# A change to a kernel

A Trainium2 kernel in raw Bass for eight cores. Each change is traced through the code before it is run; then its result is given, and at the end why.

## The inputs

From the reference program:

~~~python
kernel_name = 'mk_seq_postln_d1_jaxref_1024_5d4c30'
~~~

The reference program's inputs, by name, type and shape, before any split over the cores:

~~~text
L0_attn_hidden_states: float32 [16, 2048, 1024]
L0_attn_ln1_g: float32 [1024]
L0_attn_ln1_b: float32 [1024]
L0_attn_wq: float32 [1024, 1024]
L0_attn_bq: float32 [1024]
L0_attn_wk: float32 [1024, 1024]
L0_attn_bk: float32 [1024]
L0_attn_wv: float32 [1024, 1024]
L0_attn_bv: float32 [1024]
L0_attn_wproj: float32 [1024, 1024]
L0_attn_bproj: float32 [1024]
L0_attn_ln2_g: float32 [1024]
L0_attn_ln2_b: float32 [1024]
L0_attn_w1: float32 [1024, 4096]
L0_attn_b1: float32 [4096]
L0_attn_w2: float32 [4096, 1024]
L0_attn_b2: float32 [1024]
L0_ffn_router_w: float32 [8, 1024]
L0_ffn_Wg: float32 [8, 2816, 1024]
L0_ffn_Wu: float32 [8, 2816, 1024]
L0_ffn_Wd: float32 [8, 1024, 2816]
~~~

## The kernel

This version passes the check below. Parts that the changes do not touch are left out, as marked.

~~~python
import numpy as np
import ml_dtypes
from contextlib import ExitStack
import concourse.bass as bass
import concourse.mybir as mybir
from concourse.bass_utils import run_bass_kernel_spmd
from concourse.bass import IndirectOffsetOnAxis
from concourse.alu_op_type import AluOpType as ALU
F32 = mybir.dt.float32
BF16 = mybir.dt.bfloat16
I32 = mybir.dt.int32
U32 = mybir.dt.uint32
AF = mybir.ActivationFunctionType
AX = mybir.AxisListType
HID = 1024
HD = 64
EPS = 1e-5
E_EXP = 8
I_MOE = 2816
I_FFN = 4096
KB = 1024
TB = 128
SKIP = float(1 << 22)
NW1, NW2 = 4, 2
NWC = NW1 + NW2
def windows_for(S):
    return [(max(0, i - 128), min(S, i + 384)) for i in range(0, S, 256)]
def alpha_table(S):
    wins = windows_for(S)
    nw = len(wins)
    al = np.arange(256, dtype=np.float64) / 255.0
    row = np.zeros(512 * nw, dtype=np.float64)
    for w, (start, end) in enumerate(wins):
        L = end - start
        ov = 0 if w == 0 else 256
# ... lines 36 to 43 left out
    row = np.concatenate([row[0:1024], row[512 * (nw - 1):]])
    out = np.broadcast_to(row.astype(np.float32), (128, 1536))
    return np.ascontiguousarray(out.astype(ml_dtypes.bfloat16))
def build_program(S=2048, NSEQ=2):
    nc = bass.Bass("TRN2", target_bir_lowering=False)
    NT = S // 128
    NFB = NSEQ * S // 512
    wins = windows_for(S)
    NW = len(wins)
    NTOK = NSEQ * S
    NTA = NTOK // 128
    NBLK = 2 * NTOK // TB + E_EXP - 1
    INFO_ROWS = E_EXP * NTOK + NBLK * TB
# ... lines 57 to 62 left out
    wq = din("wq", [HID, HID], F32)
# ... lines 64 to 73 left out
    d_alpha = din("c_alpha", [128, 1536], BF16)
    d_sel = din("c_sel", [128, 32 * 128], BF16)
# ... lines 76 to 98 left out
    with ctx:
        base = (nc.sbuf_base + 31) // 32 * 32
        def place(name, shape, dtype, offset):
            return nc.alloc_sbuf_tensor_at(name, list(shape), dtype, offset=base + offset)
        def sem(name):
            return ctx.enter_context(nc.semaphore(name))
        PB = 200 * KB
        ident = place("ident", [128, 128], BF16, PB)
        ones = place("ones", [128, 128], BF16, PB + 256)
# ... lines 108 to 111 left out
        spot = {"at": PB + 960}
        def small(name, width, dtype):
            at = spot["at"]
            spot["at"] = at + (width * (2 if dtype is BF16 else 4) + 31) // 32 * 32
            return place(name, [128, width], dtype, at)
        c_ln1 = small("c_ln1", 16, F32)
        mx = small("mx", 48, F32)
        nm = [small(f"nm{b}", 128, BF16) for b in range(2)]
# ... lines 120 to 141 left out
        rowi = [small(f"rowi{b}", 8, I32) for b in range(2)]
        info_o = [small(f"info_o{b}", 32, I32) for b in range(2)]
        info_g = [small(f"info_g{b}", 4, I32) for b in range(4)]
# ... lines 145 to 158 left out
        same = small("same", 72, F32)
        wbs = small("wbs", 72, F32)
        wbd = small("wbd", 72, F32)
        vidx = small("vidx", 72, I32)
        W1 = 32 * KB
        xnT = place("xnT", [128, 8 * S], BF16, 0)
# ... lines 165 to 184 stand in the diff
        c_bproj = place("bproj", [128, HID], F32, W1 + 20 * KB)
        c_b2c = place("b2c", [128, HID], F32, W1 + 24 * KB)
        c_pb2 = place("pb2", [128, HID], F32, W1 + 28 * KB)
        xbA = [place(f"xbA{b}", [128, HID], F32, W1 + 32 * KB + b * 4 * KB) for b in range(2)]
        w1s = place("w1s", [128, 8 * I_FFN], BF16, 0)
        w2s = place("w2s", [128, 32 * HID], BF16, 64 * KB)
        h1T = place("h1T", [128, 32 * 512], BF16, 128 * KB)
        xn2T = place("xn2T", [128, 8 * 512], BF16, 160 * KB)
        xn2 = [place(f"xn2{b}", [128, HID], BF16, 168 * KB + b * 2 * KB) for b in range(2)]
        o_in = [place(f"o_in{b}", [128, HID], BF16, 172 * KB + b * 2 * KB) for b in range(4)]
        rt = [place(f"rt{b}", [128, HID], F32, 180 * KB + b * 4 * KB) for b in range(3)]
        x1b = [place(f"x1b{b}", [128, HID], BF16, 192 * KB + b * 2 * KB) for b in range(2)]
        x1T = [place(f"x1T{b}", [128, HID], BF16, 196 * KB + b * 2 * KB) for b in range(2)]
        wup = [place(f"wup{c}", [128, 11264], BF16, c * 22 * KB) for c in range(NW1)]
        wdn = [place(f"wdn{c}", [128, 11264], BF16, (88 + c * 22) * KB) for c in range(NW2)]
        xgt = [place(f"xgt{b}", [128, HID], BF16, 132 * KB + b * 2 * KB) for b in range(2)]
        xgT = [place(f"xgT{b}", [128, HID], BF16, 136 * KB + b * 2 * KB) for b in range(2)]
# ... lines 202 to 204 left out
        rg = [place(f"rg{b}", [128, HID], F32, 156 * KB + b * 4 * KB) for b in range(2)]
        outb = [place(f"outb{b}", [128, HID], F32, 164 * KB + b * 4 * KB) for b in range(2)]
        widx = place("widx", [128, NBLK * NWC], I32, 172 * KB)
# ... lines 208 to 210 left out
        pp = [ctx.enter_context(nc.psum_tensor(f"pp{i}", [128, 1024], F32)) for i in range(4)]
        psb = [pp[i // 2][:, 512 * (i % 2):512 * (i % 2) + 512] for i in range(8)]
        pbT = psb[7].bitcast(BF16)
        pbX = [psb[6].bitcast(BF16), pbT]
        pbL = psb[3].bitcast(BF16)
# ... lines 216 to 221 left out
        s_bv = sem("bv_in")
# ... lines 223 to 227 left out
        s_e0 = sem("ln1_transpose_out")
        s_w = [sem(f"w_in{b}") for b in range(2)]
        s_qkmm = sem("qkv_mm")
        s_qkev = sem("qk_out")
        s_vev = sem("v_out")
        s_mxm = sem("row_scores_mm")
        s_mxr = sem("row_max")
        s_nm = sem("row_max_tile")
        s_mtr = sem("row_max_transposed")
        s_mte = sem("row_max_out")
        s_ac = sem("att_const_in")
# ... lines 239 to 245 stand in the diff
        s_xu = [sem(f"xu_in{b}") for b in range(2)]
        s_pmm = sem("proj_mm")
        s_pev = sem("proj_out")
        s_pst = [sem(f"proj_stored{b}") for b in range(2)]
        s_w1 = [sem(f"w1_in{c}") for c in range(8)]
# ... lines 251 to 298 left out
        def stage_end(eng, who):
            n = stages["n"].get(who, 0) + 1
            stages["n"][who] = n
            eng.drain().then_inc(s_stage, 1)
            eng.wait_ge(s_stage, 5 * n)
# ... lines 304 to 316 stand in the diff
                                 (c_b1, d_b1), (c_tri, d_tri), (c_iota, d_iota), (c_ln2, d_ln2), (c_ln1, d_ln1)):
                    sp.dma_start(out=dst[:], in_=src).then_inc(s_const, 16)
            for tt in range(NT):
                n = s * NT + tt
# ... lines 321 to 331 stand in the diff
                b = n % 2
                v.wait_ge(*x_in(n))
                for h in range(2):
                    v.bn_stats(bst1[:, 6 * h:6 * h + 6], x0t[n % 3][:, 512 * h:512 * h + 512])
                v.drain()
                v.bn_aggr(mv1[b][:], bst1[:])
                v.drain()
                v.tensor_scalar(var1[b][:], mv1[b][:, 1:2], EPS, None, ALU.add).then_inc(s_var1, 1)
            def norm(tt):
                n = s * NT + tt
                b = n % 2
                v.wait_ge(s_rs1, n + 1)
                if n >= 2:
                    v.wait_ge(s_t0, n - 1)
                v.tensor_scalar(xn1[b][:], x0t[n % 3][:], mv1[b][:, 0:1], rs1[b][:],
                                ALU.subtract, ALU.mult).then_inc(s_xn1, 1)
# ... lines 348 to 354 stand in the diff
                    return
                for part in range(0 if j else 1, 3 if j < NKV - 1 else 2):
# ... lines 357 to 383 stand in the diff
                for b in range(2):
                    v.memset(nm[b][:], 0.0)
            stats(0)
            for tt in range(4):
# ... lines 388 to 394 stand in the diff
                    stats(4 * tb + 4 + i // 4)
                if tb < 3 and i % 4 == 2:
# ... lines 397 to 406 stand in the diff
                n = s * NT + tt
                a.wait_ge(s_t0, n + 1)
                for kk in range(8):
                    lo = S * kk + 128 * tt
                    i = a.activation(xnT[:, lo:lo + 128], pbL[:, 128 * kk:128 * kk + 128], AF.Identity,
                                     bias=c_ln1[:, 8 + kk:9 + kk], scale=c_ln1[:, kk:kk + 1])
                i.then_inc(s_e0, 1)
            def row_max_out(t):
                n = s * NT + t
                a.wait_ge(s_mtr, n + 1)
                a.activation(mT[:, 128 * t:128 * t + 128], pbL[:, 0:128], AF.Copy).then_inc(s_mte, 1)
            if s == 0:
                a.wait_ge(s_zero, 1)
                a.dma_start(out=info_hbm.rearrange("(p n) f -> p (n f)", p=128), in_=skipt[:]).then_inc(s_zst, 16)
# ... lines 421 to 423 left out
            for G in range(96):
                tb, i = G // 16, G % 16
                if G < 64:
                    dst, bias = (qT, c_bq) if i < 8 else (kT, c_bk)
                    j = i % 8
# ... lines 429 to 492 stand in the diff
            if s == 0:
                t.wait_ge(s_const, 16 * 9)
            for tt in range(4):
                ln1_rows(tt)
            for G in range(96):
                tb, i, pk = G // 16, G % 16, G % 3
                if i == 0 and tb < 4:
                    t.wait_ge(s_e0, s * NT + 4 * tb + 4)
                if G == 0:
                    t.wait_ge(s_w[0], 16 * (2 * s + 1))
                if G == 8:
                    t.wait_ge(s_w[1], 16 * (s + 1))
                if G == 64:
                    t.wait_ge(s_w[0], 16 * (2 * s + 2))
                if G >= 67:
# ... lines 508 to 516 stand in the diff
                        m = t.matmul(psb[pk], wb[:, 1024 * kk + 128 * j:1024 * kk + 128 * j + 128],
                                     xnT[:, S * kk + 512 * tb:S * kk + 512 * tb + 512],
                                     start=(kk == 0), stop=(kk == 7))
                    else:
                        tt, ob = (G - 64) // 2, G % 2
                        m = t.matmul(psb[pk], xnT[:, S * kk + 128 * tt:S * kk + 128 * tt + 128],
                                     wbuf[0][:, 1024 * kk + 512 * ob:1024 * kk + 512 * ob + 512],
# ... lines 524 to 537 stand in the diff
        tiles_to = np.concatenate([[0], np.cumsum([ktiles[w] for w, hp in units])]).astype(int).tolist()
        NS = tiles_to[-1]
        def sp_att(sp, s):
            pass
        w_up2, wub2, w_dn2, wdb2 = (w.rearrange("r (a c) -> (r a) c", c=512).rearrange("(q a) c -> q (a c)", a=4)
                                    for w in (w_up, wub_hbm, w_dn, wdb_hbm))
        NCU, NCD = E_EXP * NW1 * 11 // 2, E_EXP * NW2 * 11 // 2
        w12 = [(w1b_hbm.rearrange("r (a c) -> (r a) c", c=2048), w1.rearrange("r (a c) -> (r a) c", c=2048)),
# ... lines 546 to 553 stand in the diff
                g.wait_ge(s_cv[i % 4], 16 * (i // 4))
            if i < NCF:
                (dst, src), r = w12[i // 16], 128 * (i % 16)
            elif i < NCF + NCU:
                dst, src, r = wub2, w_up2, 128 * (i - NCF)
            else:
                dst, src, r = wdb2, w_dn2, 128 * (i - NCF - NCU)
            g.dma_start(out=dst[r:r + 128, :], in_=src[r:r + 128, :]).then_inc(s_cv[i % 4], 16)
        def pool_att(g, s):
            g.dma_start(out=wbufP[:].rearrange("p (kk o) -> p kk o", kk=8),
# ... lines 564 to 570 stand in the diff
                L, c0, n = end - start, S * hp + start, s * NS + tiles_to[u] + kt
                dst = pp[n % 2]
                if n >= 2:
                    t.wait_ge(s_ex, n - 1)
                for r in range(2):
                    k = 128 * (16 * (w % 2) + 2 * hp + r)
                    t.matmul(dst[:, 512 * r:512 * r + L], c_sel[64 * r:64 * r + 64, k:k + 128],
                             mT[64 * r:64 * r + 64, start:end], start=True, stop=False)
                for r in range(2):
# ... lines 580 to 585 stand in the diff
                L, n = end - start, s * NU + u
                if kt == 0 and n >= 2:
# ... lines 588 to 613 stand in the diff
                n = s * NU + u
                b = n % 2
                if step == 0:
# ... lines 617 to 624 stand in the diff
            for u, (w, hp) in enumerate(units):
                L, n = wins[w][1] - wins[w][0], s * NU + u
                for kt in range(ktiles[w]):
                    m = s * NS + tiles_to[u] + kt
                    if kt == 0 and n >= 2:
                        a.wait_ge(s_av, n - 1)
                    a.wait_ge(s_sc, m + 1)
                    a.activation(ex[n % 2][kt][:].rearrange("p (r q) -> p r q", r=2)[:, :, 0:L],
                                 pp[m % 2][:].rearrange("p (r q) -> p r q", r=2)[:, :, 0:L], AF.Exp,
# ... lines 634 to 645 stand in the diff
                v.wait_ge(s_wr, n + 1)
# ... lines 647 to 662 stand in the diff
            for tt in range(NT):
                b, n = tt % 2, s * NT + tt
                sp.wait_ge(s_pev, 2 * n + 2)
                sp.dma_start(out=base_hbm[128 * n:128 * n + 128, :], in_=base_t[b][:]).then_inc(s_pst[b], 16)
                sp.dma_start(out=o_hbm[128 * n:128 * n + 128, :], in_=o_bf[b][:]).then_inc(s_pst[b], 16)
            for b in range(2):
                sp.wait_ge(s_pst[b], 32 * (s + 1) * NT // 2)
        def act_proj(a, s):
            for tt in range(NT):
                if tt >= 2:
                    a.wait_ge(s_pev, s * 2 * NT + 2 * (tt - 1))
                a.dma_start(out=x0t2[tt % 2][:], in_=x[s, 128 * tt:128 * tt + 128, :]).then_inc(s_xu[tt % 2], 16)
        def dve_proj(v, s):
            v.wait_ge(s_pc, 32 * (s + 1))
            v.tensor_add(c_pb2[:], c_bproj[:], c_b2c[:])
# ... lines 678 to 685 stand in the diff
                    pk = (g + 1) % 2
                    lo, hi = 512 * ob, 512 * ob + 512
                    v.wait_ge(s_pmm, s * 2 * NT + g + 1)
                    if ob == 0 and s * NT + tt >= 2:
                        v.wait_ge(s_pst[b], 32 * (s * NT // 2 + tt // 2))
# ... lines 691 to 696 stand in the diff
                tt, ob, pk = g // 2, g % 2, (g + 1) % 2
                if g >= 2:
                    t.wait_ge(s_pev, s * 2 * NT + g - 1)
                for kk in range(8):
                    i = t.matmul(psb[pk][:], ctxT[:, S * kk + 128 * tt:S * kk + 128 * tt + 128],
                                 wbufP[:, 1024 * kk + 512 * ob:1024 * kk + 512 * ob + 512],
                                 start=(kk == 0), stop=(kk == 7))
                i.then_inc(s_pmm, 1)
        def sp_ffn(sp):
            def o_rows(k):
                for ti in range(4):
                    n = 4 * k + ti
                    if k:
                        sp.wait_ge(s_xn, n - 3)
                    sp.dma_start(out=o_in[ti][:], in_=o_hbm[128 * n:128 * n + 128, :]).then_inc(s_oin[ti], 16)
            def base_rows(n):
                if n >= 3:
                    sp.wait_ge(s_rst[n % 3], 16 * (n // 3))
                    sp.wait_ge(s_x1b, n - 2)
                sp.dma_start(out=rt[n % 3][:], in_=base_hbm[128 * n:128 * n + 128, :]).then_inc(s_bs[n % 3], 16)
# ... lines 717 to 719 left out
            for k in range(NFB):
                if k + 1 < NFB:
                    o_rows(k + 1)
                for ti in range(4):
                    n = 4 * k + ti
                    sp.wait_ge(s_x1, n + 1)
                    sp.dma_start(out=r_hbm[128 * n:128 * n + 128, :], in_=rt[n % 3][:]).then_inc(s_rst[n % 3], 16)
                    sp.wait_ge(s_x1b, n + 1)
                    sp.dma_start(out=xb_hbm[128 * n:128 * n + 128, :], in_=x1b[n % 2][:]).then_inc(s_xst[n % 2], 16)
                    if n + 3 < NTA:
                        base_rows(n + 3)
            for b in range(3):
                sp.wait_ge(s_rst[b], 16 * ((NTA + 2 - b) // 3))
            for b in range(2):
                sp.wait_ge(s_xst[b], 16 * NTA // 2)
        def act_ffn(a):
# ... lines 736 to 744 left out
            for k in range(NFB):
                for ii in range(32):
                    a.wait_ge(s_f1, 32 * k + ii + 1)
                    a.activation(h1T[:, 512 * ii:512 * ii + 512], psb[(40 * k + ii) % 4][:], AF.Gelu,
# ... lines 749 to 755 left out
        pbY = psb[6][:].bitcast(BF16)
        def pe_ffn(t):
            def ln2_rows(n):
# ... lines 759 to 761 left out
                for j in range(8):
                    i = t.transpose(pbT[:, 128 * j:128 * j + 128], xn2[n % 2][:, 128 * j:128 * j + 128], ident[:])
# ... lines 764 to 779 left out
            def rank(k):
# ... lines 781 to 784 left out
                t.matmul(psb[4][:, 32:64], ones[:], maskb[:], start=True, stop=True).then_inc(s_rk, 1)
# ... lines 786 to 829 left out
        def dve_ffn(v):
            def stats2(k):
# ... lines 832 to 839 left out
                v.tensor_scalar(var2[:], mv2[:].rearrange("p (t f) -> p t f", f=2)[:, :, 1], EPS, None,
                                ALU.add).then_inc(s_var2, 1)
            def norm2(n):
# ... lines 843 to 846 left out
                v.tensor_scalar(xn2[n % 2][:], o_in[ti][:], mv2[:, 2 * ti:2 * ti + 1], rs2[:, ti:ti + 1],
                                ALU.subtract, ALU.mult).then_inc(s_xn, 1)
# ... lines 849 to 855 left out
            def ffn_out(k, gi):
# ... lines 857 to 861 left out
                v.tensor_tensor(ap, psb[(40 * k + 32 + gi) % 4][:], ap, ALU.add).then_inc(s_f2ev, 1)
                v.drain()
                v.bn_stats(bst[:, 6 * h:6 * h + 6], ap)
            def ln3(n):
# ... lines 866 to 869 left out
                v.tensor_scalar(var_e[b][:], mv[b][:, 1:2], EPS, None, ALU.add).then_inc(s_var3, 1)
                v.wait_ge(s_rs3, n + 1)
                v.tensor_scalar(rt[n % 3][:], rt[n % 3][:], mv[b][:, 0:1], rst[b][:],
                                ALU.subtract, ALU.mult).then_inc(s_x1, 1)
# ... lines 874 to 882 left out
            def route(k):
# ... lines 884 to 889 left out
                v.tensor_copy(lg4[:], psb[5][:, 0:32]).then_inc(s_lgc, 1)
# ... lines 891 to 908 left out
                v.tensor_tensor(maskb[:].rearrange("p (t e) -> p t e", t=4), ohv[:, :, 0, :], ohv[:, :, 1, :],
                                ALU.add).then_inc(s_rmk, 1)
# ... lines 911 to 923 left out
                for ti in range(4):
                    dst = bases[:, 8 * ti + 8:8 * ti + 16] if ti < 3 else base8[:]
# ... lines 926 to 1048 left out
        def pool_moe(g, bc_info, bc_wu, bc_wd, bc_tok):
# ... lines 1050 to 1053 left out
            def down_in(b, c):
                at = NWC * b + NW1 + c
# ... lines 1056 to 1121 left out
        def pe_moe(t):
# ... lines 1123 to 1140 left out
            for b in range(NBLK):
                xT = xgT[b % 2]
                t.wait_ge(s_te, 7 * b if b else 1)
                for c in range(NG):
# ... lines 1145 to 1147 left out
                    for kk in range(8):
                        piece, at = (8 * c + kk) // NU8, (8 * c + kk) % NU8
# ... lines 1150 to 1175 left out
        def act_moe(a):
            def x_rows(b):
                m = 7 * b - 1 if b else 0
                a.wait_ge(s_xtr, b + 1)
                a.activation(xgT[b % 2][:], pbX[m % 2], AF.Copy).then_inc(s_te, 1)
            def h_rows(b, j):
# ... lines 1182 to 1184 left out
                a.activation(hT[:, 512 * j:512 * j + w], pbX[m % 2][:, 0:w], AF.Copy).then_inc(s_te, 1)
# ... lines 1186 to 1201 left out
        def dve_moe(v):
            def finish(b):
                v.wait_ge(s_rstd, b + 1)
                if b >= 2:
                    v.wait_ge(s_ysc[b % 2], 16 * (b // 2))
                v.tensor_scalar(outb[b % 2][:], rg[b % 2][:], mv[b % 2][:, 0:1], rst[b % 2][:],
                                ALU.subtract, ALU.mult).then_inc(s_ob, 1)
            for b in range(NBLK):
                for j in range(6):
                    if j == 2 and b:
                        finish(b - 1)
                    n = 6 * b + j
                    w = 512 if j < 5 else 256
                    ups = psb[(NG * b + 2 * j + 1) % 4][:, 0:512] if j < 5 else psb[(NG * b + 10) % 4][:, 256:512]
                    v.wait_ge(s_silu, n + 1)
                    v.wait_ge(s_p1, NG * b + min(2 * j + 2, NG))
                    v.tensor_tensor(h_tm[:, 512 * j:512 * j + w], silu_t[n % 2][:, 0:w], ups,
                                    ALU.mult).then_inc(s_h, 1)
                v.wait_ge(s_rg[b % 2], 16 * (b // 2 + 1))
                for half in range(2):
                    ap = rg[b % 2][:, 512 * half:512 * half + 512]
                    v.wait_ge(s_dn, 2 * b + half + 1)
                    v.scalar_tensor_tensor(ap, psb[4 + half][:], info_g[b % 4][:, 3:4].bitcast(F32), ap,
                                           ALU.mult, ALU.add).then_inc(s_dev, 1)
# ... lines 1226 to 1230 left out
                v.tensor_scalar(var_e[b % 2][:], mv[b % 2][:, 1:2], EPS, None, ALU.add).then_inc(s_var, 1)
            finish(NBLK - 1)
        block = ctx.enter_context(nc.Block())
        @block.tensor
        def pe_program(t):
            with nc.allow_low_precision(reason="bf16 operands per problem tolerance"):
                for s in range(NSEQ):
# ... lines 1238 to 1247 left out
        def act_program(a):
            with nc.allow_low_precision(reason="bf16 operands per problem tolerance"):
                for s in range(NSEQ):
# ... lines 1251 to 1260 left out
        def dve_program(v):
            with nc.allow_low_precision(reason="bf16 operands per problem tolerance"):
                for s in range(NSEQ):
# ... lines 1264 to 1274 left out
        def pool_program(g):
            bc_info = g.to_reg(INFO_ROWS - 1)
            bc_wu = g.to_reg(E_EXP * NW1 * 128 - 1)
            bc_wd = g.to_reg(E_EXP * NW2 * 128 - 1)
            bc_tok = g.to_reg(NTOK - 1)
            for s in range(NSEQ):
                pool_qkv(g, s)
# ... lines 1282 to 1287 stand in the diff
            pool_moe(g, bc_info, bc_wu, bc_wd, bc_tok)
        @block.sync
        def sp_program(sp):
            for s in range(NSEQ):
                sp_qkv(sp, s)
                stage_end(sp, "sp")
                sp_att(sp, s)
                stage_end(sp, "sp")
                sp_proj(sp, s)
                stage_end(sp, "sp")
            sp_ffn(sp)
            stage_end(sp, "sp")
# ... lines 1300 to 1306 left out
def iota_table(ntok):
# ... lines 1308 to 1314 left out
    t[:, 152:216] = np.tril(np.ones((8, 8), np.float32)).reshape(1, 64)
# ... lines 1316 to 1333 left out
def _prep_inputs(kw, shard_x, w_up, w_dn):
    bf = ml_dtypes.bfloat16
    rep = lambda a: np.ascontiguousarray(
        np.broadcast_to(np.asarray(a, np.float32), (128, a.shape[-1])))
    S = shard_x.shape[1]
    m = {
        "x": np.ascontiguousarray(shard_x, dtype=np.float32),
        "wq": np.ascontiguousarray(kw["L0_attn_wq"], np.float32),
# ... lines 1342 to 1350 left out
        "c_ones": np.ones((128, 128), dtype=np.float32).astype(bf),
        "c_alpha": alpha_table(S),
        "c_sel": sel_table(),
# ... lines 1354 to 1370 left out
def kernel(**kw):
    x_full = np.asarray(kw["L0_attn_hidden_states"], np.float32)
    B, S, _ = x_full.shape
    n_cores = 8
    per = B // n_cores
# ... lines 1376 to 1380 left out
~~~

## The check

Each version is built for the chip and then run in the instruction-level simulator with its race detector on. The run must end, and the outputs must be finite and agree with the reference within bounds. A version can fail by a data race, a semaphore race, a deadlock, NaN or inf, wrong values, a read of memory that it has not written, or a refusal by the build. The simulator fills memory that was never written with NaN and refuses most reads of bytes that still belong to an earlier tile.

## Change 1, to the kernel above

~~~diff
--- before.py
+++ after.py
@@ -165,20 +165,20 @@
         ctxT = place("ctx", [128, 8 * S], BF16, 0)
         qT = place("qT", [128, 8 * S], BF16, W1)
         kT = place("kT", [128, 8 * S], BF16, W1 + 32 * KB)
-        v_aug = place("v_aug", [128, NT * 1536], BF16, 96 * KB)
-        wbuf = [place(f"wbuf{b}", [128, 8 * 1024], BF16, 144 * KB + b * 16 * KB) for b in range(2)]
-        skipt = place("skipt", [128, INFO_ROWS * 4 // 128], I32, 144 * KB)
-        x0t = [place(f"x0t{b}", [128, HID], F32, 176 * KB + b * 4 * KB) for b in range(3)]
-        xn1 = [place(f"xn1{b}", [128, HID], BF16, 188 * KB + b * 2 * KB) for b in range(2)]
-        c_bv = place("bv", [128, HID], F32, 192 * KB)
-        mT = place("mT", [128, S], BF16, 196 * KB)
-        ex = [[place(f"ex{b}{kt}", [128, 1024], BF16, (144 + 8 * b + 2 * kt) * KB) for kt in range(4)]
+        v_tm = place("v_tm", [128, NT * 1024], BF16, 96 * KB)
+        wbuf = [place(f"wbuf{b}", [128, 8 * 1024], BF16, 128 * KB + b * 16 * KB) for b in range(2)]
+        skipt = place("skipt", [128, INFO_ROWS * 4 // 128], I32, 128 * KB)
+        ex = [[place(f"ex{b}{kt}", [128, 1024], BF16, (128 + 8 * b + 2 * kt) * KB) for kt in range(4)]
               for b in range(2)]
-        c_sel = place("sel_row", [128, 32 * 128], BF16, 160 * KB)
-        c_alpha = place("alpha", [128, 1536], BF16, 168 * KB)
-        tmp256 = [place(f"tmp{b}", [128, 256], BF16, 171 * KB + b * 512) for b in range(2)]
-        rec = [place(f"rec{b}", [128, 512], F32, 172 * KB + b * 2 * KB) for b in range(2)]
-        wbufP = place("wbufP", [128, 8 * 1024], BF16, 176 * KB)
+        wbufP = place("wbufP", [128, 8 * 1024], BF16, 144 * KB)
+        x0t = [place(f"x0t{b}", [128, HID], F32, 160 * KB + b * 4 * KB) for b in range(3)]
+        xn1 = [place(f"xn1{b}", [128, HID], BF16, 172 * KB + b * 2 * KB) for b in range(2)]
+        c_bv = place("bv", [128, HID], F32, 176 * KB)
+        mT = place("mT", [128, S], BF16, 180 * KB)
+        c_sel = place("sel_row", [128, 32 * 128], BF16, 184 * KB)
+        c_alpha = place("alpha", [128, 1536], BF16, 192 * KB)
+        tmp256 = [place(f"tmp{b}", [128, 256], BF16, 195 * KB + b * 512) for b in range(2)]
+        rec = [place(f"rec{b}", [128, 512], F32, 196 * KB + b * 2 * KB) for b in range(2)]
         base_t = [place(f"base{b}", [128, HID], F32, W1 + b * 4 * KB) for b in range(2)]
         o_bf = [place(f"obf{b}", [128, HID], BF16, W1 + 8 * KB + b * 2 * KB) for b in range(2)]
         x0t2 = [place(f"x0u{b}", [128, HID], F32, W1 + 12 * KB + b * 4 * KB) for b in range(2)]
@@ -239,7 +239,9 @@
         s_sc = sem("score_mm")
         s_ex = sem("exp_out")
         s_av = sem("value_mm")
+        s_ln = sem("den_read")
         s_wr = sem("den_inverse")
+        s_xa = sem("x_plus_bproj")
         s_ctx = sem("ctx_read")
         s_wp = sem("wproj_in")
         s_pc = sem("proj_const_in")
@@ -304,13 +306,11 @@
         def key_block(j):
             return max(0, 256 * j - 128), min(S, 256 * j + 128)
         NKV = S // 256 + 1
-        NF = 16 * NT
+        TQ = 9
+        NPQ = 8 * TQ
+        NFS = 2 * NPQ + 24 * (NT - 1 - TQ) + 16
         def x_in(n):
             return s_x0[n % 3], 16 * (n // 3 + 1)
-        def fills(G):
-            if G < 32:
-                return (0, 0) if G < 16 else (G - 16, G - 15)
-            return min(NF, 16 + 4 * (G - 32)), min(NF, 20 + 4 * (G - 32))
         def sp_qkv(sp, s):
             if s == 0:
                 for dst, src in ((ident, d_ident), (ones, d_ones), (c_bq, d_bq), (c_bk, d_bk),
@@ -321,11 +321,24 @@
                 if n >= 3:
                     sp.wait_ge(s_xn1, n - 2)
                 sp.dma_start(out=x0t[n % 3][:], in_=x[s, 128 * tt:128 * tt + 128, :]).then_inc(s_x0[n % 3], 16)
-                if tt == 3:
+                if s == 0 and tt == 3:
                     sp.dma_start(out=c_bv[:], in_=d_bv).then_inc(s_bv, 16)
-            sp.wait_ge(s_qkmm, s * 96 + 64)
-            sp.dma_start(out=c_sel[:], in_=d_sel).then_inc(s_ac, 16)
-            sp.dma_start(out=c_alpha[:], in_=d_alpha).then_inc(s_ac, 16)
+            if s == 0:
+                sp.dma_start(out=c_sel[:], in_=d_sel).then_inc(s_ac, 16)
+                sp.dma_start(out=c_alpha[:], in_=d_alpha).then_inc(s_ac, 16)
+        def row_max_tile(v, s, t):
+            n, j = s * NT + t, (t + 1) // 2
+            parts = mx[:].rearrange("p (h b) -> p h b", b=3)
+            dst = nm[n % 2][:].rearrange("p (r a h) -> p r a h", r=2, a=4)
+            if n >= 2:
+                v.wait_ge(s_mtr, n - 1)
+            v.drain()
+            for part in range(0 if j else 1, 2 if j < NKV - 1 else 1):
+                i = v.tensor_tensor(dst[:, :, (j - 1 + part) % 2, :],
+                                    parts[:, :, part].unsqueeze(1).broadcast_to([128, 2, 16]),
+                                    parts[:, :, part + 1].unsqueeze(1).broadcast_to([128, 2, 16]), ALU.max)
+            i.then_inc(s_nm, 1)
+            v.drain()
         def dve_qkv(v, s):
             def stats(tt):
                 n = s * NT + tt
@@ -348,7 +361,7 @@
             def row_max(f):
                 t, h = f // 16, f % 16
                 j = (t + 1) // 2
-                v.wait_ge(s_mxm, s * NF + f + 1)
+                v.wait_ge(s_mxm, s * NFS + f + 1)
                 if 2 <= j <= NKV - 3:
                     v.tensor_reduce(mx[:, 3 * h:3 * h + 3], pp[2 + f % 2][:, 0:768].rearrange("p (b k) -> p b k", b=3),
                                     AX.X, ALU.max).then_inc(s_mxr, 1)
@@ -357,27 +370,11 @@
                     lo, hi = (e - (256 * j - 384) for e in key_block(j - 1 + part))
                     i = v.tensor_reduce(mx[:, 3 * h + part:3 * h + part + 1], pp[2 + f % 2][:, lo:hi], AX.X, ALU.max)
                 i.then_inc(s_mxr, 1)
-            def row_max_tile(t):
-                n, j = s * NT + t, (t + 1) // 2
-                parts = mx[:].rearrange("p (h b) -> p h b", b=3)
-                dst = nm[n % 2][:].rearrange("p (r a h) -> p r a h", r=2, a=4)
-                if n >= 2:
-                    v.wait_ge(s_mtr, n - 1)
-                v.drain()
-                for part in range(0 if j else 1, 2 if j < NKV - 1 else 1):
-                    i = v.tensor_tensor(dst[:, :, (j - 1 + part) % 2, :],
-                                        parts[:, :, part].unsqueeze(1).broadcast_to([128, 2, 16]),
-                                        parts[:, :, part + 1].unsqueeze(1).broadcast_to([128, 2, 16]), ALU.max)
-                i.then_inc(s_nm, 1)
-                v.drain()
             def v_out(g):
                 tt, ob = g // 2, g % 2
-                dst = v_aug[:, 1536 * tt + 768 * ob:1536 * tt + 768 * ob + 768]
                 v.wait_ge(s_qkmm, s * 96 + 64 + g + 1)
-                v.tensor_tensor(dst.rearrange("p (h a d) -> p h a d", h=4, a=3)[:, :, 0:3:2, :],
-                                psb[(64 + g) % 3].rearrange("p (h a d) -> p h a d", h=4, a=2),
-                                c_bv[:, 512 * ob:512 * ob + 512].rearrange("p (h a d) -> p h a d", h=4, a=2),
-                                ALU.add).then_inc(s_vev, 1)
+                v.tensor_tensor(v_tm[:, 1024 * tt + 512 * ob:1024 * tt + 512 * ob + 512], psb[(64 + g) % 3],
+                                c_bv[:, 512 * ob:512 * ob + 512], ALU.add).then_inc(s_vev, 1)
             if s == 0:
                 v.memset(half_neg[:], -0.5)
                 v.memset(skipt[:], int(SKIP)).then_inc(s_zero, 1)
@@ -388,7 +385,7 @@
                 if tt < 3:
                     stats(tt + 1)
                 norm(tt)
-            v.wait_ge(s_bv, 16 * (s + 1))
+            v.wait_ge(s_bv, 16)
             for G in range(96):
                 tb, i = G // 16, G % 16
                 if tb < 3 and i % 4 == 0:
@@ -397,10 +394,12 @@
                     norm(4 * tb + 4 + i // 4)
                 if G > 64:
                     v_out(G - 65)
-                for f in range(*fills(G)):
-                    row_max(f)
-                    if f % 16 == 15:
-                        row_max_tile(f // 16)
+                if G >= 24:
+                    P = G - 24
+                    row_max(2 * P)
+                    row_max(2 * P + 1)
+                    if P % 8 == 7:
+                        row_max_tile(v, s, P // 8)
             v_out(31)
         def act_qkv(a, s):
             def ln1_out(tt):
@@ -429,64 +428,58 @@
                     a.wait_ge(s_qkmm, s * 96 + G + 1)
                     a.activation(dst[:, S * j + 512 * tb:S * j + 512 * tb + 512], psb[G % 3], AF.Identity,
                                  bias=bias[:, j:j + 1]).then_inc(s_qkev, 1)
+                if G >= 35 and G % 8 == 3:
+                    row_max_out((G - 35) // 8)
                 if tb < 3 and i % 4 == 3:
                     ln1_out(4 * tb + 4 + i // 4)
-                if G >= 34 and G % 4 == 2 and (G - 34) // 4 < NT - 1:
-                    row_max_out((G - 34) // 4)
-            row_max_out(NT - 1)
+            row_max_out(TQ - 1)
         def pool_qkv(g, s):
+            def w_in(b, src):
+                g.dma_start(out=wbuf[b][:].rearrange("p (kk o) -> p kk o", kk=8),
+                            in_=src.rearrange("(kk p) o -> p kk o", p=128)).then_inc(s_w[b], 16)
             if s == 0:
                 g.dma_start(out=c_rt[:].rearrange("p (kk e) -> p kk e", kk=8),
                             in_=router_t.rearrange("(kk p) e -> p kk e", p=128)).then_inc(s_rt, 16)
                 g.wait_ge(s_zst, 16)
-            def w_in(b, src):
-                g.dma_start(out=wbuf[b][:].rearrange("p (kk o) -> p kk o", kk=8),
-                            in_=src.rearrange("(kk p) o -> p kk o", p=128)).then_inc(s_w[b], 16)
-            w_in(0, wq)
+            if s == 0:
+                w_in(0, wq)
             w_in(1, wk)
-            c = s * (NCQ + NCA)
             for tt in range(NT):
                 n = s * NT + tt
                 g.wait_ge(s_var1, n + 1)
                 g.tensor_tensor(rs1[n % 2][:], var1[n % 2][:], half_neg[:, 0:1], ALU.pow).then_inc(s_rs1, 1)
-                if s == 0 and tt == 3:
-                    g.memset(v_aug[:].rearrange("p (h a d) -> p h a d", a=3, d=64)[:, :, 1, :], 1.0)
-                if tt >= 4:
-                    for i in range(3):
-                        convert(g, c + 3 * (tt - 4) + i)
             g.wait_ge(s_qkmm, s * 96 + 56)
             w_in(0, wv)
-            for i in range(3 * (NT - 4), NCQ):
-                convert(g, c + i)
+            for i in range(NCQ):
+                convert(g, s * (NCQ + NCA) + i)
         def pe_qkv(t, s):
             def ln1_rows(tt):
                 n = s * NT + tt
                 t.wait_ge(s_xn1, n + 1)
                 if n:
                     t.wait_ge(s_e0, n)
-                if s * NT + max(0, tt - 11):
-                    t.wait_ge(s_mte, s * NT + max(0, tt - 11))
+                if tt >= 12:
+                    t.wait_ge(s_mte, s * NT + (tt - 10) // 2)
                 for j in range(8):
                     i = t.transpose(pbL[:, 128 * j:128 * j + 128], xn1[n % 2][:, 128 * j:128 * j + 128], ident[:])
                 i.then_inc(s_t0, 1)
-            def row_scores(f):
-                tt, h = f // 16, f % 16
-                j, r, c0, dst = (tt + 1) // 2, 64 * (h % 2), S * (h // 2), pp[2 + f % 2]
-                n = s * NF + f
-                if n >= 2:
-                    t.wait_ge(s_mxr, n - 1)
+            def row_scores(P):
+                tt, c0 = P // 8, S * (P % 8)
+                j, n = (tt + 1) // 2, s * NFS + 2 * P
+                if P:
+                    t.wait_ge(s_mxr, n)
                 first, at = max(0, 256 * j - 384), 256 * j - 384
-                mid, last = min(S, 256 * j + 128), min(S, 256 * j + 384)
-                i = t.matmul(dst[:, first - at:mid - at], qT[r:r + 64, c0 + 128 * tt:c0 + 128 * tt + 128],
+                mid, last = 256 * j + 128, 256 * j + 384
+                for r in (0, 64):
+                    t.matmul(pp[2 + r // 64][:, first - at:512], qT[r:r + 64, c0 + 128 * tt:c0 + 128 * tt + 128],
                              kT[r:r + 64, c0 + first:c0 + mid], start=True, stop=True)
-                if j < NKV - 1:
-                    i = t.matmul(dst[:, 512:512 + last - mid], qT[r:r + 64, c0 + 128 * tt:c0 + 128 * tt + 128],
-                                 kT[r:r + 64, c0 + mid:c0 + last], start=True, stop=True)
-                i.then_inc(s_mxm, 1)
+                for r in (0, 64):
+                    t.matmul(pp[2 + r // 64][:, 512:768], qT[r:r + 64, c0 + 128 * tt:c0 + 128 * tt + 128],
+                             kT[r:r + 64, c0 + mid:c0 + last], start=True, stop=True).then_inc(s_mxm, 1)
             def row_max_rows(tt):
                 n = s * NT + tt
                 t.wait_ge(s_nm, n + 1)
-                t.wait_ge(s_e0, s * NT + min(NT, tt + 12))
+                t.wait_ge(s_e0, s * NT + min(NT, 2 * tt + 12))
                 if n:
                     t.wait_ge(s_mte, n)
                 t.transpose(pbL[:, 0:128], nm[n % 2][:], ident[:]).then_inc(s_mtr, 1)
@@ -508,9 +501,8 @@
                     t.wait_ge(s_vev, s * 32 + G - 66)
                 elif G >= 3:
                     t.wait_ge(s_qkev, s * 64 + G - 2)
-                f, fend = fills(G)
-                if f < fend and G % 16 == 0:
-                    t.wait_ge(s_qkev, s * 64 + min(64, G))
+                if G in (24, 32, 64):
+                    t.wait_ge(s_qkev, s * 64 + G // 24 * 16)
                 for kk in range(8):
                     if G < 64:
                         wb, j = wbuf[i // 8], i % 8
@@ -524,14 +516,13 @@
                                      start=(kk == 0), stop=(kk == 7))
                     if kk == 7:
                         m.then_inc(s_qkmm, 1)
-                    if kk % 2 and f < fend:
-                        if f >= 16 and f % 16 == 8:
-                            row_max_rows(f // 16 - 1)
-                        row_scores(f)
-                        f += 1
+                    if kk == 3 and G >= 24:
+                        if G >= 35 and G % 8 == 3:
+                            row_max_rows((G - 35) // 8)
+                        row_scores(G - 24)
                 if tb < 3 and i % 4 == 3:
                     ln1_rows(4 * tb + 4 + i // 4)
-            row_max_rows(NT - 1)
+            row_max_rows(TQ - 1)
         units = [(w, hp) for w in range(NW) for hp in range(8)]
         NU = len(units)
         ktiles = [(end - start) // 128 for start, end in wins]
@@ -546,8 +537,8 @@
                (w2b_hbm.rearrange("(q a) c -> q (a c)", a=2), w2.rearrange("(q a) c -> q (a c)", a=2))]
         NCF = 32
         NCV = NCF + NCU + NCD
-        NCF3 = 3
-        NCQ = 46
+        NCF3 = 4
+        NCQ = 24
         NCA = (NCV - NCF3 * NTA) // NSEQ - NCQ
         def convert(g, i):
             if i >= 4:
@@ -564,7 +555,43 @@
                         in_=wproj.rearrange("(kk p) o -> p kk o", p=128)).then_inc(s_wp, 16)
             for i in range(NCA):
                 convert(g, s * (NCQ + NCA) + NCQ + i)
+        NSL = 25 * (NT - 1 - TQ) + 17
+        def first_slot(u):
+            return min(NSL, 3 * u if u < 8 else 4 * u - 8 if u < 24 else 3 * u + 16)
+        def slot(u, kt):
+            i = first_slot(u) + kt
+            if i >= first_slot(u + 1):
+                return None
+            t = min(NT - 1, TQ + i // 25)
+            k = i - 25 * (t - TQ)
+            if k == (24 if t < NT - 1 else 16):
+                return t, 8, 0
+            return (t, k // 3, k % 3) if t < NT - 1 else (t, k // 2, k % 2)
+        def slot_fills(t, hp, step):
+            return 2 * NPQ + 24 * (t - TQ) + (3 if t < NT - 1 else 2) * hp + step
+        pbF = psb[7]
         def pe_att(t, s):
+            def row_slot(tt, hp, step):
+                n = s * NT + tt
+                if hp == 8:
+                    t.wait_ge(s_nm, n + 1)
+                    t.transpose(pbF.bitcast(BF16)[:, 0:128], nm[n % 2][:], ident[:]).then_inc(s_mtr, 1)
+                    return
+                j, c0 = (tt + 1) // 2, S * hp
+                at, mid = 256 * j - 384, min(S, 256 * j + 128)
+                t.wait_ge(s_mxr, s * NFS + slot_fills(tt, hp, step))
+                if hp == 0 and step == 0:
+                    t.wait_ge(s_mte, n)
+                if step < 2:
+                    r = 64 * step
+                    i = t.matmul(pbF[:, 0:mid - at], qT[r:r + 64, c0 + 128 * tt:c0 + 128 * tt + 128],
+                                 kT[r:r + 64, c0 + at:c0 + mid], start=True, stop=True)
+                else:
+                    last = min(S, mid + 256)
+                    for r in (0, 64):
+                        i = t.matmul(pbF[:, 4 * r:4 * r + last - mid], qT[r:r + 64, c0 + 128 * tt:c0 + 128 * tt + 128],
+                                     kT[r:r + 64, c0 + mid:c0 + last], start=True, stop=True)
+                i.then_inc(s_mxm, 1)
             def scores(u, kt):
                 w, hp = units[u]
                 start, end = wins[w]
@@ -580,6 +607,8 @@
                     i = t.matmul(dst[:, 512 * r:512 * r + L], kT[64 * r:64 * r + 64, c0 + 128 * kt:c0 + 128 * kt + 128],
                                  qT[64 * r:64 * r + 64, c0:c0 + L], start=False, stop=True)
                 i.then_inc(s_sc, 1)
+                if slot(u, kt):
+                    row_slot(*slot(u, kt))
             def values(u, kt):
                 w, hp = units[u]
                 start, end = wins[w]
@@ -588,26 +617,44 @@
                     t.wait_ge(s_ctx, n - 1)
                 t.wait_ge(s_ex, s * NS + tiles_to[u] + kt + 1)
                 for r in range(2):
-                    at = 1536 * (start // 128 + kt) + 192 * hp + 64 * r
-                    i = t.matmul(pp[2 + n % 2][:, 512 * r:512 * r + L], v_aug[:, at:at + 128],
-                                 ex[n % 2][kt][:, 512 * r:512 * r + L], start=(kt == 0), stop=(kt == ktiles[w] - 1))
+                    at = 1024 * (start // 128 + kt) + 128 * hp + 64 * r
+                    t.matmul(psb[4 + n % 2][64 * r:64 * r + 64, 0:L], v_tm[:, at:at + 64],
+                             ex[n % 2][kt][:, 512 * r:512 * r + L], start=(kt == 0), stop=(kt == ktiles[w] - 1),
+                             tile_position=(0, 64 * r))
+            def sums(u, kt):
+                w, hp = units[u]
+                L, n = wins[w][1] - wins[w][0], s * NU + u
+                if kt == 0 and n:
+                    t.wait_ge(s_ln, n)
+                for r in range(2):
+                    i = t.matmul(psb[6][64 * r:64 * r + 64, 0:L], ones[:, 0:64], ex[n % 2][kt][:, 512 * r:512 * r + L],
+                                 start=(kt == 0), stop=(kt == ktiles[w] - 1), tile_position=(0, 64 * r))
                 if kt == ktiles[w] - 1:
                     i.then_inc(s_av, 1)
-            t.wait_ge(s_ac, 32 * (s + 1))
+            t.wait_ge(s_ac, 32)
             for u, (w, hp) in enumerate(units):
-                before = ktiles[units[u - 1][0]] if u else 0
+                done = ktiles[units[u - 1][0]] if u else 0
+                if hp == 0 and w >= 4:
+                    t.wait_ge(s_mte, s * NT + min(NT, 2 * w + 3))
                 scores(u, 0)
                 scores(u, 1)
-                for kt in range(min(2, before)):
+                for kt in range(min(2, done)):
                     values(u - 1, kt)
-                for kt in range(2, ktiles[w]):
-                    scores(u, kt)
-                    if kt < before:
-                        values(u - 1, kt)
-                for kt in range(ktiles[w], before):
-                    values(u - 1, kt)
+                scores(u, 2)
+                for kt in range(min(2, done)):
+                    sums(u - 1, kt)
+                if done > 2:
+                    values(u - 1, 2)
+                if ktiles[w] > 3:
+                    scores(u, 3)
+                if done > 2:
+                    sums(u - 1, 2)
+                if done > 3:
+                    values(u - 1, 3)
+                    sums(u - 1, 3)
             for kt in range(ktiles[units[-1][0]]):
                 values(NU - 1, kt)
+                sums(NU - 1, kt)
         def act_att(a, s):
             def inverse(u, step):
                 L = wins[units[u][0]][1] - wins[units[u][0]][0]
@@ -617,8 +664,7 @@
                     a.wait_ge(s_av, n + 1)
                     if n >= 2:
                         a.wait_ge(s_ctx, n - 1)
-                    a.activation(rec[b][0:64, 0:L], pp[2 + b][64:128, 0:L], AF.Ln)
-                    a.activation(rec[b][64:128, 0:L], pp[2 + b][0:64, 512:512 + L], AF.Ln)
+                    a.activation(rec[b][:, 0:L], psb[6][:, 0:L], AF.Ln).then_inc(s_ln, 1)
                 else:
                     a.drain()
                     a.activation(rec[b][:, 0:L], rec[b][:, 0:L], AF.Exp, scale=-1.0).then_inc(s_wr, 1)
@@ -634,12 +680,37 @@
                                  scale=scale).then_inc(s_ex, 1)
                     if u >= 2 and kt < 2:
                         inverse(u - 2, kt)
+                    row = slot(u, kt)
+                    if row and row[1] == 8:
+                        a.wait_ge(s_mtr, s * NT + row[0] + 1)
+                        a.activation(mT[:, 128 * row[0]:128 * row[0] + 128], pbF.bitcast(BF16)[:, 0:128],
+                                     AF.Copy).then_inc(s_mte, 1)
             for u in (NU - 2, NU - 1):
                 inverse(u, 0)
                 inverse(u, 1)
         def dve_att(v, s):
-            v.wait_ge(s_ac, 32 * (s + 1))
-            for u, (w, hp) in enumerate(units):
+            def row_max(t, hp, step):
+                if hp == 8:
+                    return
+                j = (t + 1) // 2
+                heads = mx[:].rearrange("p (h b) -> p h b", b=3)
+                v.wait_ge(s_mxm, s * NFS + slot_fills(t, hp, step) + 1)
+                if step < 2:
+                    h, w = 2 * hp + step, min(S, 256 * j + 128) - 256 * j + 128
+                    if w == 256:
+                        i = v.tensor_reduce(heads[:, h, 0:2], pbF.rearrange("p (b k) -> p b k", b=2), AX.X, ALU.max)
+                    else:
+                        v.tensor_reduce(mx[:, 3 * h:3 * h + 1], pbF[:, 0:256], AX.X, ALU.max)
+                        i = v.tensor_reduce(mx[:, 3 * h + 1:3 * h + 2], pbF[:, 256:256 + w], AX.X, ALU.max)
+                else:
+                    w = min(S, 256 * j + 384) - 256 * j - 128
+                    i = v.tensor_reduce(heads[:, 2 * hp:2 * hp + 2, 2],
+                                        pbF.rearrange("p (b k) -> p b k", b=2)[:, :, 0:w], AX.X, ALU.max)
+                i.then_inc(s_mxr, 1)
+                if hp == 7 and step == (2 if t < NT - 1 else 1):
+                    row_max_tile(v, s, t)
+            def finish(u):
+                w, hp = units[u]
                 start, end = wins[w]
                 L, ov, n = end - start, 0 if w == 0 else 256, s * NU + u
                 b, al, cc = n % 2, 512 * (0 if w == 0 else 1 if w < NW - 1 else 2), S * hp + start
@@ -647,16 +718,21 @@
                 v.tensor_tensor(rec[b][:, 0:L], rec[b][:, 0:L], c_alpha[:, al:al + L], ALU.mult)
                 v.drain()
                 if w:
-                    for r in (0, 64):
-                        v.tensor_tensor(tmp256[b][r:r + 64, :], pp[2 + b][r:r + 64, 8 * r:8 * r + 256],
-                                        rec[b][r:r + 64, 0:256], ALU.mult)
-                for r in (0, 64):
-                    i = v.tensor_tensor(ctxT[r:r + 64, cc + ov:cc + L], pp[2 + b][r:r + 64, 8 * r + ov:8 * r + L],
-                                        rec[b][r:r + 64, ov:L], ALU.mult)
-                i.then_inc(s_ctx, 1)
+                    v.tensor_tensor(tmp256[b][:], psb[4 + b][:, 0:256], rec[b][:, 0:256], ALU.mult)
+                v.tensor_tensor(ctxT[:, cc + ov:cc + L], psb[4 + b][:, ov:L], rec[b][:, ov:L],
+                                ALU.mult).then_inc(s_ctx, 1)
                 if w:
                     v.drain()
                     v.tensor_tensor(ctxT[:, cc:cc + 256], ctxT[:, cc:cc + 256], tmp256[b][:], ALU.add)
+            v.wait_ge(s_ac, 32)
+            for u, (w, hp) in enumerate(units):
+                for kt in range(ktiles[w]):
+                    if slot(u, kt):
+                        row_max(*slot(u, kt))
+                    if kt == 1 and u >= 2:
+                        finish(u - 2)
+            finish(NU - 2)
+            finish(NU - 1)
         def sp_proj(sp, s):
             sp.dma_start(out=c_bproj[:], in_=d_bproj).then_inc(s_pc, 16)
             sp.dma_start(out=c_b2c[:], in_=d_b2).then_inc(s_pc, 16)
@@ -678,8 +754,7 @@
             for tt in range(NT):
                 b = tt % 2
                 v.wait_ge(s_xu[b], 16 * (s * NT // 2 + tt // 2 + 1))
-                v.tensor_add(xbA[b][:], x0t2[b][:], c_bproj[:])
-                v.drain()
+                v.wait_ge(s_xa, s * NT + tt + 1)
                 v.scalar_tensor_tensor(x0t2[b][:], x0t2[b][:], 2.0, c_pb2[:], ALU.mult, ALU.add)
                 for ob in range(2):
                     g = 2 * tt + ob
@@ -691,6 +766,17 @@
                     v.drain()
                     v.tensor_tensor(base_t[b][:, lo:hi], psb[pk][:], x0t2[b][:, lo:hi], ALU.add)
                     v.tensor_tensor(o_bf[b][:, lo:hi], psb[pk][:], xbA[b][:, lo:hi], ALU.add).then_inc(s_pev, 1)
+        def pool_proj(g, s):
+            if s + 1 < NSEQ:
+                g.dma_start(out=wbuf[0][:].rearrange("p (kk o) -> p kk o", kk=8),
+                            in_=wq.rearrange("(kk p) o -> p kk o", p=128)).then_inc(s_w[0], 16)
+            g.wait_ge(s_pc, 32 * (s + 1))
+            for tt in range(NT):
+                b = tt % 2
+                g.wait_ge(s_xu[b], 16 * (s * NT // 2 + tt // 2 + 1))
+                if tt >= 2:
+                    g.wait_ge(s_pev, s * 2 * NT + 2 * (tt - 1))
+                g.tensor_tensor(xbA[b][:], x0t2[b][:], c_bproj[:], ALU.add).then_inc(s_xa, 1)
         def pe_proj(t, s):
             t.wait_ge(s_wp, 16 * (s + 1))
             for g in range(2 * NT):
@@ -1282,6 +1368,7 @@
                 stage_end(g, "pool")
                 pool_att(g, s)
                 stage_end(g, "pool")
+                pool_proj(g, s)
                 stage_end(g, "pool")
             pool_ffn(g, bc_info)
             stage_end(g, "pool")
~~~

### Trace

1. The hunks in order.
 - Memory map: `v_aug` becomes `v_tm` (96–128K). `wbuf` moves to 128–160K, `ex` to 128–144K, `wbufP` to 144–160K, `x0t` to 160K, `xn1` to 172K, `c_bv` to 176K, `mT` to 180K, `c_sel` to 184K, `c_alpha` to 192K, `tmp256` to 195K, `rec` to 196–200K.
 - New semaphores `s_ln` and `s_xa`.
 - Row maxima: tiles 0–8 in qkv (`TQ = 9`), the rest in attention slots.
 - `c_bv`, `c_sel` and `c_alpha` are loaded once.
 - `row_max_tile` is hoisted, and `v_out` is plain.
 - ACT and PE qkv interleaving is rescheduled; the Pool conversion counts change.
 - `pe_att` gains `row_slot` on bank 7, column-tiled values in banks 4/5 and sums in bank 6.
 - `act_att`, `dve_att`, `dve_proj` and the new `pool_proj` follow.

2. Map. With S = 2048, `v_tm` is 16·1024·2 = 32 KiB, so it ends at 128K. `ex` lies on `wbuf[0]` and `wbufP` on `wbuf[1]`; a `stage_end` separates their uses. `rec` ends at 200K, where `PB` begins. `skipt` is 41856·4/128 = 1308 words at 128K. Its store raises `s_zst`, and `g.wait_ge(s_zst, 16)` precedes `w_in`. The proj buffers lie in 32–72K, so the once-loaded `c_bv`, `c_sel` and `c_alpha` survive into s=1. Their one-time waits (16, 32, 32) match.

3. `s_w[0]`: wq gives 16, wv 32, the prefetch in `pool_proj` 48, wv 64. PE waits 16, 32, 48, 64. The prefetch writes 128–144K, which `ex` left before the stage. Closed.

4. Does `row_scores` in qkv read unwritten `kT`? At G=32, tile 1 has j=1, last=640, so keys of tb 1 are needed. The added wait gives only 32//24·16 = 16. The generic `s_qkev` wait gives G-2 = 30, however, and head pair 0 of tb 1 was group 24. At G=33, pair 1 is group 25 against 31. At G=64 the generic wait gives 62, covering tb 2. The thin constant does no harm.

5. Row-score banks in qkv: r=0 goes to `pp[2]` (banks 4, 5), r=64 to `pp[3]` (6, 7). Each row tile keeps its own banks. `s_mxr >= n` frees them for the next P. `s_mxm` rises twice per P, and DVE waits 2P+1 and 2P+2. For j=0, columns 384:512 and 512:768 are written, and exactly those are reduced.

6. `pbL` order: row maxima tile 0 at G=35 precedes `ln1_rows(12)`, which waits `s_mte` 1. `row_max_rows(0)` waits `s_e0` 12, supplied by ACT at G=31. Tile 1 at G=43 waits 14, then `ln1_rows(14)` waits `s_mte` 2. ACT issues the copies in the same order. Tile 8 comes after the loop, after P=71. No cycle.

7. Counts: NFS = 144 + 24·6 + 16 = 304. `slot_fills(9,0,0)` = 144, and for t=15 the last step is 144+144+15 = 303. Slots: NSL = 167, `first_slot(8)` = 24 and `first_slot(24)` = 88; slot 166 is t=15, hp 8. Window 4 needs tile 10, finished by slot 49, while u=32 starts at slot 112. Window 6 needs tile 14 (slot 149) against 160 at u=48. The waits on `s_mte` can be met.

8. Attention waits: `sums(u-1,0)` waits `s_ln` for inverse(u-2,0), which ACT issues after exp(u,0); scores(u,0) is already issued. `values(u-1,0)` waits `s_ctx` u-2, from finish(u-3) in DVE unit u-1. The inverse waits `s_av`, raised in PE unit u-1. The tail with u=63 needs `s_ln` 63 from the tail inverse of unit 62, whose sums are done. No deadlock.

9. Values: two groups open in one bank, with output partitions 0–63 and 64–127. The Trainium skill's PSUM page says a starting matmul clears bits only in the quadrants it writes, and that different column tiles may use one bank on disjoint partitions. Bits stay intact, and the same holds for bank 6. `ones` is loaded before PE starts.

10. `row_slot`, steps 0 and 1. Step 0 writes bank 7 from row tile 0. Step 1 writes from row tile 64, after `t.wait_ge(s_mxr, ...)` has counted step 0's reduction. Ordered.

11. `row_slot`, step 2: `for r in (0, 64):` issues `t.matmul(pbF[:, 4 * r:4 * r + last - mid], qT[r:r + 64, ...], kT[r:r + 64, ...])`. For t=9: j=5, mid=1408, last=1664; r=0 writes columns 0:256 of bank 7 and r=64 writes 256:512 of the same bank, all 128 partitions. The contraction operands start at partitions 0 and 64, so these are different row tiles. Does anything separate the pair? The `s_mxr` wait stands before both; only the second carries `s_mxm`. No wait lies between them. The Trainium skill's PSUM page states that different row tiles may not access one bank at once, that software must synchronise them, and that measured pairs in one bank and quadrant raise a collision. The TensorE page says row-tile matmuls start about 4 ns apart; in-order completion does not keep them apart. Disjoint columns give no protection. The pair first occurs at slot 2 (u=0, kt=2), then eight times for every tile 9–14.

12. Could other row-tiled pairs share a bank? `scores` uses `dst[:, 512*r:...]`, one bank per r for both the `c_sel` and `kT` matmuls. The qkv pairs were settled in step 5. Step 2 of `row_slot` is the exception.

13. DVE shapes: step 2 with t=14 has w=128 and reads columns 0:128 and 256:384, both written. t=15 reduces 256 and 128 columns of 384. Values are consistent.

14. `pool_proj`: `xbA` reuse waits `s_pev` 2(tt-1). DVE waits `s_xa` before overwriting `x0t2`. All operands are in SBUF, legal for Pool. Conversions: 296-128 = 168, 84 per sequence, 24+60. The FFN conversion lines are left out.

15. Weighing: counts, waits, aliases and shapes close. The one fault is the unsynchronised pair of different row tiles into bank 7, present on every schedule from the first attention unit. The forecast is a PSUM bank conflict, with residual doubt over whether the detector flags two writes of one engine.

Verdict before the run: it fails with a data race (chance of passing: 27 in 100).

### Result

The version failed with a data race.

~~~text
PsumBankConflict: PSUM bank conflict (core 0): PE WRITE(pp3) and the earlier PE WRITE(pp3) both use PSUM bank 7, partitions 0-31, and nothing orders them: the earlier instruction is PE instruction #1208 and engine PE is only synchronized with PE instructions through #1203. PSUM collision: two Tensor Engine matmuls from different row tiles (stationary operands at SBUF partitions 0 and 64, tiling mode 64x128) write the same PSUM bank quadrant (partitions 0-127 and 0-127) without ordering. The PE array runs different row tiles of one tiling mode concurrently; on trn2 this is NRT error 1004 (PSUM_COLLISION) at 4 or more fp32 columns per matmul and silently wrong sums at 1-2 columns.
Prior Instruction I-1641 :  PE Matmult out=[dt.float32@pp3_set+512:[[1024, 128], [1, 256]]] in=[dt.bfloat16@kT_110_set+1408:[[16384, 64], [1, 256]], dt.bfloat16@qT_109_set+1152:[[16384, 64], [1, 128]]] start_tensor_calc=True stop_tensor_calc=True tile_size=(64, 128) tile_position=(0, 0) 
Current Instruction I-1642 :  PE Matmult out=[dt.float32@pp3_set+768:[[1024, 128], [1, 256]]] in=[dt.bfloat16@kT_110_set+1049984:[[16384, 64], [1, 256]], dt.bfloat16@qT_109_set+1049728:[[16384, 64], [1, 128]]] start_tensor_calc=True stop_tensor_calc=True tile_size=(64, 128) tile_position=(64, 0)  update:S[row_scores_mm]++1
~~~

## Trying a fix

Step 11 found this fault. I-1641 is its r=0 write for t=9, stationary operand at partition 0; I-1642 is the r=64 write, which alone raises row_scores_mm. No bank is free, so the first needs a completion count that PE awaits before issuing the second.

~~~diff
--- before.py
+++ after.py
@@ -243,4 +243,5 @@
         s_wr = sem("den_inverse")
         s_xa = sem("x_plus_bproj")
+        s_rp = sem("row_pair_first")
         s_ctx = sem("ctx_read")
         s_wp = sem("wproj_in")
@@ -590,6 +591,10 @@
                     last = min(S, mid + 256)
                     for r in (0, 64):
+                        if r:
+                            t.wait_ge(s_rp, 8 * (s * (NT - 1 - TQ) + tt - TQ) + hp + 1)
                         i = t.matmul(pbF[:, 4 * r:4 * r + last - mid], qT[r:r + 64, c0 + 128 * tt:c0 + 128 * tt + 128],
                                      kT[r:r + 64, c0 + mid:c0 + last], start=True, stop=True)
+                        if not r:
+                            i.then_inc(s_rp, 1)
                 i.then_inc(s_mxm, 1)
             def scores(u, kt):
~~~

The first matmul's completion now precedes the second's issue. Tiles 9 to 14 give 48 pairs a sequence, so the awaited counts run 1 to 96 and each is raised just before its wait; PE cannot stall there. The second starting matmul clears written bits only, and the first result stays readable. One more semaphore is used. Remaining doubt lies in a fault later in attention or projection that the first stop hid. Chance of passing: 86 in 100.

The patched version failed with a data race.

~~~text
RaceCondition: Single-core race (core 0)
READ(pb2_145) without proper synchronization with prior op WRITE(pb2_145) which is DVE instruction #787, but this READ is only synchronized with DVE instructions through #786.
Prior Instruction I-36023 : DVE TensorTensor out=[dt.float32@pb2_145_set:[[1024, 128], [1, 1024]]] in=[dt.float32@bproj_143_set:[[1024, 128], [1, 1024]], dt.float32@b2c_144_set:[[1024, 128], [1, 1024]]] op=AluOpType.add 
Current Instruction I-36026 : DVE TensorScalarPtr out=[dt.float32@x0u0_141_set:[[1024, 128], [1, 1024]]] in=[dt.float32@x0u0_141_set:[[1024, 128], [1, 1024]], 2, dt.float32@pb2_145_set:[[1024, 128], [1, 1024]]] op0=AluOpType.mult reverse0=False op1=AluOpType.add reverse1=False apply_transpose=False is_tensor_scalar_addr=False is_scalar_tensor_tensor=True is_tensor_tensor_scan=False negate_second_output=False 
~~~

### A second try, on top of the first

The first fault is gone: PE passes the attention pairs, and a fault that it hid now shows in the projection. I-36023, DVE instruction #787, is `v.tensor_add(c_pb2[:], c_bproj[:], c_b2c[:])`. I-36026 is the `v.scalar_tensor_tensor` that reads `c_pb2`, while DVE is synchronized with its own instructions only through #786. The change moved the `xbA` addition to Pool and removed the `v.drain()` that followed it on DVE; that drain also covered the `c_pb2` write. The new `s_xa` wait covers Pool's work and says nothing of DVE's addition. A repair has to complete the one addition per sequence before the first read, so one drain directly after it suffices. The `x0t2` write still has the printed `v.drain()` before `base_t` reads it, and `xbA` is covered by `s_xa`.

~~~diff
--- before.py
+++ after.py
@@ -757,4 +757,5 @@
             v.wait_ge(s_pc, 32 * (s + 1))
             v.tensor_add(c_pb2[:], c_bproj[:], c_b2c[:])
+            v.drain()
             for tt in range(NT):
                 b = tt % 2
~~~

The drain finishes the `c_pb2` write before every reader in the same sequence, and it changes no count and no address, so it can neither deadlock nor overlap anything. The other DVE dependences of the projection keep a drain or a semaphore. The run has now reached the first projection; the second sequence, the FFN and the expert stage remain unproven, with the prefetch of wq and the changed conversion counts as the main doubts. Chance of passing: 86 in 100.

The patched version passed the check.

The run confirms both mends together: the check passes through the second sequence, the FFN and the expert stage (not run on a chip). The patch cures both faults, since the `s_rp` count is raised when the first matmul completes and the new `v.drain()` finishes the `c_pb2` write. It gives up the overlap of the two matmuls of each step-2 pair, which the bank does not allow, and adds one semaphore. The rest of the change stays.

## Why change 1 failed

The rule that decides the pair is the one that step 11 takes from the PSUM page: different row tiles must not write one bank and quadrant at the same time, software must synchronise them, and disjoint columns do not help. Before the change each row tile had its own banks, `pp[2 + f % 2]`, and the `s_mxr` wait freed them.

The second fault has its own rule: a DVE read of what DVE has just written needs a wait or an explicit drain between them; the Trainium skill's Vector engine page says that the automatic DRAIN does not make such a read safe. The drain after the `xbA` addition gave `c_pb2` that protection.

A chip would be harmed by the pair too: each matmul writes 256 columns (128 for tiles 13 and 14), and from 4 fp32 columns up the PSUM page reports `PSUM_COLLISION`, status 1004 (this kernel: not run on a chip).

The trace in hindsight. The forecast of a PSUM bank conflict was right. Step 11 decided it and named the exact pair, at the first step-2 slot. The message settles step 15's doubt: the detector does flag two PE writes.

Step 15 is false in "The one fault". The second run showed another, in `dve_proj`, which the first stop had hidden. Step 14 followed `xbA` and `x0t2` but passed over the `v.drain()` that the change removed, and so over `c_pb2`.

To carry over. When a change packs matmuls whose operands start at different partitions (row tiles) into one PSUM bank and quadrant, look for a completion wait between them, even for disjoint columns. When it moves an operation off an engine, check which other reads the removed drain protected.
